# A change to a kernel

A Trainium2 kernel in raw Bass. Each change is traced through the code before it is run; then its result is given, and at the end why.

## The inputs

The reference program's inputs, by name, type and shape:

~~~text
x: float32 [16, 256, 256]
ctx_1024: float32 [16, 256, 256]
mask_BxS2_bk1: bool [16, 256]
L0_attn_A: float32 [64, 64]
L0_attn_Bm: float32 [256, 64]
L0_attn_W_imp: float32 [256, 64]
L0_attn_W_router: float32 [64, 256]
L0_attn_compress: float32 [64, 256, 128]
L0_attn_K: float32 [8192, 128]
L0_attn_V: float32 [8192, 256]
L0_xattn_Wq: float32 [256, 1024]
L0_xattn_Wkv: float32 [256, 2048]
L0_xattn_Wo: float32 [1024, 256]
L0_xattn_bo: float32 [256]
L0_ffn_controller: float32 [256, 32, 4]
L0_ffn_f1: float32 [256, 32, 4, 32]
L0_ffn_bias: float32 [32, 4, 32]
L0_ffn_f2: float32 [32, 4, 32, 256]
~~~

## The kernel

This version passes the check below. Parts that the changes do not touch are left out, as marked.

~~~python
from contextlib import ExitStack
import numpy as np
import concourse.bass as bass
from concourse import mybir
F32 = mybir.dt.float32
F32R = mybir.dt.float32r
U32 = mybir.dt.uint32
U8 = mybir.dt.uint8
ALU = mybir.AluOpType
ACT = mybir.ActivationFunctionType
AX = mybir.AxisListType.X
P = 128
B, S, D = 16, 256, 256
KT = D // P
TT = S // P
SD = 64
NC = 64
R = 128
NK = 8192
TOPK = 8
KW = 1024
H, DH = 16, 64
INNER = H * DH
NP = H // 2
# ... lines 25 to 27 left out
NG = B * S // GT
NT = B * S // P
NQ = SLOTS // 4
RAD = 16
EPS = 1e-5
K_SCALE = float(R) ** -0.5
# ... lines 34 to 40 stand in the diff
CH = 2048
NCH = NK // CH
PER = CH // CB
SCORES = NK // CB
# ... lines 45 to 49 left out
def turn_jobs(c):
# ... lines 51 to 56 left out
    if cross:
        jobs += [("Q", c, j) for j in range(4)]
    if prep:
        jobs += [("q", c + 2, 0)]
    if cross:
        jobs += [("PV", c, j) for j in range(NP // 2)]
# ... lines 63 to 69 left out
JOB = {key: n for n, key in enumerate(key for c in range(-3, B + 1) for key in turn_jobs(c))}
def build(nc, x, xT, xTs, ctxT, mcol, A, AT, BmT, WimpT, WrT, comp, KmT, V, Wq, Wk, Wv, Wo, bo, ctrl, f1, fb, f2,
          ident, eye2, spread, tie, cidx, out):
    rsc = nc.dram_tensor("den_scratch", [4, 2, 4, S], F32, kind="Internal").ap()
    scd = nc.dram_tensor("shared_compress", [B * KT, P * R], F32, kind="Internal").ap()
    x2d = nc.dram_tensor("x2_scratch", [B * S, D], F32, kind="Internal").ap()
    with ExitStack() as ctx:
        names = {}
        def sem(name):
            if name not in names:
                names[name] = ctx.enter_context(nc.semaphore(name))
            return names[name]
        def sb(stack, name, shape, dt=F32):
            return stack.enter_context(nc.sbuf_tensor(name, shape, dt))
        def ps(name, cols):
            return ctx.enter_context(nc.psum_tensor(name, [P, cols], F32))
        big = ps("score_bank", 4 * CB)
        side = ps("side_bank", 4 * CB)
        simb = side[:, 0:2 * CB]
        scp = [big[:, 0:2 * CB], big[:, 2 * CB:4 * CB]]
        sp_ = [simb[:, 0:CB], simb[:, CB:2 * CB]]
# ... lines 91 to 93 left out
        pp = [side[:, (2 + i) * CB:(3 + i) * CB] for i in range(2)]
        scb = [scp[0][:, 0:CB], scp[0][:, CB:2 * CB], scp[1][:, 0:CB]]
        den = scp[1][:, CB:CB + S]
        idn = sb(ctx, "identity", [P, P])
        neghalf = sb(ctx, "neghalf", [P, 2])
        main = ctx.enter_context(ExitStack())
        kh = sb(main, "keysT_hi", [P, NK], F32R)
        raw = main.enter_context(ExitStack())
        kraw = sb(raw, "keysT_raw", [P, NK])
        wraw = sb(raw, "comp_then_wqkv_raw", [P, 2, 3, KT, INNER])
        raw.close()
        kl = sb(main, "keysT_lo", [P, NK], F32R)
        wh, wl = sb(main, "wqkv_hi", [P, 3, KT, INNER], F32R), sb(main, "wqkv_lo", [P, 3, KT, INNER], F32R)
        wo = sb(main, "wo", [P, NP, D])
# ... lines 108 to 112 left out
        xt = sb(main, "xT_in", [P, KT, S])
# ... lines 114 to 116 left out
        pw = sb(pre, "A_pow", [P, RAD + 1, SD])
        qw = sb(pre, "A16_pow", [P, RAD + 1, SD])
        tpw = [sb(pre, f"AT_pow{i}", [SD, 2 * SD]) for i in range(8)]
        bmt = sb(pre, "Bm_T", [P, P])
        wit = sb(pre, "Wimp_T", [SD, D])
        wrt = sb(pre, "Wrouter_T", [P, KT, NC])
        ba = sb(pre, "Bm_A_pow", [P, KT, RAD, SD])
        gt = sb(pre, "scan_partial", [P, B, RAD])
        ht = sb(pre, "h_final_T", [SD, B])
        hm = sb(pre, "h_proj_diag", [P, KT, B, 32])
        impe = sb(pre, "importance", [P, S])
        imx = sb(pre, "imp_small", [P, 4])
        rte = sb(pre, "router_exp", [P, NT, NC])
        rmx = sb(pre, "router_max", [P, NT])
        rsm = sb(pre, "router_sum", [P, NT])
        rrc = sb(pre, "router_recip", [P, NT])
        uwd = sb(pre, "token_weight_diag", [P, TT, B * B])
# ... lines 134 to 137 left out
        cst = sb(pre, "comp_stage", [P, CH])
        scs = xs[:, 0, :, :, :].rearrange("p h b s -> p (h b s)")
        xs_step = xs[:, :, :, :, :].rearrange("p k h b (i n) -> p k h i b n", n=RAD)
        comp_at = [wraw[:, g // 3, g % 3, :, :].rearrange("p k c -> p (k c)") for g in range(6)]
# ... lines 142 to 147 stand in the diff
        cv = sb(work, "cand_val", [P, TT, NCH * 8])
        ci = sb(work, "cand_idx", [P, TT, NCH * 8], U32)
        cf = sb(work, "cand_idx_f", [P, NCH * 8])
        v8 = sb(work, "top_val", [P, TT, TOPK])
        p8 = sb(work, "top_pos", [P, TOPK], U32)
        eq = sb(work, "pos_onehot", [P, TOPK, NCH * 8])
        i8 = sb(work, "top_idx", [P, TT, TOPK], U32)
        nb = sb(work, "neg_max", [P, TT])
        w8 = sb(work, "top_weight", [P, TT, TOPK])
        wsum = sb(work, "weight_sum", [P, TT, 2])
        vg = sb(work, "v_rows", [P, TOPK, D])
        acc = sb(work, "x_sum", [P, TT, D])
        st = sb(work, "ln_stats", [P, TT, 6])
        ag = sb(work, "ln_aggr", [P, TT, 2])
        ve = sb(work, "ln_var", [P, TT])
        rs = sb(work, "ln_rstd", [P, TT])
        st2 = sb(work, "ln2_stats", [P, TT, 6])
        ag2 = sb(work, "ln2_aggr", [P, TT, 2])
        ve2 = sb(work, "ln2_var", [P, TT])
        rs2 = sb(work, "ln2_rstd", [P, TT])
        x1 = [sb(work, f"x1_{i}", [P, TT, D]) for i in range(2)]
        x1h = sb(work, "x1T_hi", [P, KT, S], F32R)
        shared = work.enter_context(ExitStack())
        rden = sb(shared, "den_recip", [P, S])
        shared.close()
# ... lines 173 to 180 stand in the diff
        exl = ctx.enter_context(ExitStack())
        xall = sb(exl, "x2_all", [P, B, 2, D])
        pma = sb(exl, "permT_all", [P, B * S])
# ... lines 184 to 192 left out
        dtt = sb(exl, "dispatchedT", [P, NT, KT, SLOTS, 4])
# ... lines 194 to 202 left out
        rs3 = [sb(d3, f"rstd3_{u}", [P, 1]) for u in range(U)]
        d3.close()
# ... lines 205 to 210 stand in the diff
        x2_g = x2d.rearrange("(j t p) d -> p j t d", p=P, t=2)
        f2_t = f2.rearrange("(j i) p d -> j p i d", i=2)
        out_t = out.rearrange("(n p) d -> n p d", p=P)
        block = ctx.enter_context(nc.Block())
        def need(eng, name, v):
            if v > 0:
                eng.wait_ge(sem(name), v)
        def job_bank(key):
            return pp[JOB[key] % 2]
        def job_free(eng, key):
            need(eng, f"proj_free{JOB[key] % 2}", JOB[key] // 2)
# ... lines 222 to 245 left out
        rt_bank = [sp_[0], sp_[1], bank4[:, 0, :], bank4[:, 2, :]]
        tr_bank = [bank4[:, 1, :], bank4[:, 3, :], sp_[0], sp_[1]]
        WCHUNKS = [(w, n, k) for n, w in ((2, Wv), (1, Wk), (0, Wq)) for k in range(KT)]
        @block.sync
        def _(sp):
            sp.dma_start(pw[:, 1, :], A).then_inc(sem("A_in"), 16)
            sp.dma_start(tpw[0][:, :], AT).then_inc(sem("A_in"), 16)
            sp.dma_start(bmt[:, :], BmT).then_inc(sem("bmt_in"), 16)
# ... lines 254 to 273 stand in the diff
                if 0 <= m < B:
                    need(sp, "ctx_lo", m)
                    sp.dma_start(ct[:, :, :], ctxT[:, :, m * S:(m + 1) * S]).then_inc(sem("ct_in"), 16)
# ... lines 277 to 282 left out
                if 0 < a + 1 < B:
                    if a >= 0:
                        job_full(sp, ("q", a, 0))
                    sp.dma_start(xt[:, :, :], xT[:, :, (a + 1) * S:(a + 2) * S]).then_inc(sem("xt_in"), 16)
# ... lines 287 to 297 left out
                for h in range(2):
                    n = 2 * c + h
                    if 0 <= c < B and n < 2 * B - 1:
# ... lines 301 to 303 left out
                        need(sp, "sim_full", NP * c + 4 * h + 4)
                        for o in range(2):
                            sp.dma_start(kt[64 * o:64 * o + 64, 4 * h:4 * h + 4, :],
                                         rsc[n % 4, o].unsqueeze(0).to_broadcast([64, 4, S])).then_inc(sem(f"rb_in{h}"), 16)
# ... lines 308 to 310 left out
            for n in range(NT):
                need(sp, "out_done", n + 1)
                sp.dma_start(out_t[n], xall[:, n // 2, n % 2, :]).then_inc(sem(f"out_stored{n % 4}"), 16)
            for u in range(4):
                sp.wait_ge(sem(f"out_stored{u}"), 16 * NT // 4)
        @block.tensor
        def _(pe):
            def mm(o, l, r, start=True, stop=True):
                return nc.tensor.matmul(o, l, r, start=start, stop=stop, skip_group_check=True)
            def mm3(o, lh, ll, rh, rl, first, last):
# ... lines 321 to 329 stand in the diff
                    pe.wait_ge(sem("pow_evac"), r)
                src, n = (pw, 1 << r) if r < 4 else (qw, 1 << (r - 4))
                m = 7 if r == 7 else n
                last = mm(scp[r % 2][:, 0:m * SD], tpw[r][:, :],
                          src[0:SD, 1:1 + m, :].rearrange("p a b -> p (a b)"))
                if r < 7:
                    last = mm(scp[r % 2][0:SD, 512:512 + 2 * SD], src[0:SD, n, :], tpw[r][:, :])
                last.then_inc(sem("pow_pe"), 1)
            def bm_powers(hf):
                for k in range(KT):
                    r = slice(k * SD, (k + 1) * SD)
                    last = mm((sp_, pp)[hf][k][:, :], bmt[r, :], pw[r, 8 * hf:8 * hf + 8, :].rearrange("p a b -> p (a b)"))
                last.then_inc(sem("ba_pe"), 1)
            def router(n):
                h, b0 = n // 2, n % 2 * 8
                for k in range(KT):
                    for o in range(2):
                        last = mm(rt_bank[n][o * NC:(o + 1) * NC, :], wrt[:, k, :], xs[:, k, h, b0 + o:b0 + 8:2, :],
                                  start=(k == 0), stop=(k == KT - 1))
                last.then_inc(sem("router_pe"), 1)
            def router_transpose(n):
                pe.wait_ge(sem("router_evac"), n + 1)
                for i in range(4):
# ... lines 353 to 398 stand in the diff
                    for c in range(4):
# ... lines 400 to 417 stand in the diff
            pe.wait_ge(sem("pre_dve"), PRE_DVE["nd_done"])
            for g in range(NG_SC):
                pe.wait_ge(sem(f"comp_in{g}"), 16)
                if g >= 4:
                    pe.wait_ge(sem(("sc_act", "sc_dve")[g % 2]), (g - 4) // 2 + 1)
                for c in range(4):
# ... lines 424 to 432 stand in the diff
                n, batch, tile, r = score_block(c, e)
                if not 0 <= batch < B:
                    return
# ... lines 436 to 441 stand in the diff
            def project(key, weight, cols, rh, rl):
                job_free(pe, key)
                for o in range(2):
                    cs = slice(cols + o * P, cols + (o + 1) * P)
                    for k in range(KT):
                        last = mm3(job_bank(key)[:, o * S:(o + 1) * S], wh[:, weight, k, cs], wl[:, weight, k, cs],
                                   rh[:, k, :], rl[:, k, :], k == 0, k == KT - 1)
                last.then_inc(full(key), 1)
            def x1_transpose(batch, tile):
                need(pe, "x1_done", TT * batch + tile + 1)
                need(pe, "exp_done", H * batch + tile - 1)
                for k in range(KT):
                    last = nc.tensor.transpose(sp_[tile][:, k * P:(k + 1) * P],
                                               x1[batch % 2][:, tile, k * P:(k + 1) * P], idn[:, :])
                last.then_inc(sem("x1T_pe"), 1)
            def sims(c, p):
                if p % 2 == 0:
                    job_done(pe, ("K", c, p // 2))
                    job_done(pe, ("Q", c, p // 2))
                need(pe, "exp_done", H * c + 2 * p)
                for k in range(KT):
                    for o in range(2):
                        r = slice(64 * o, 64 * o + 64)
                        last = mm(sp_[o][:, k * S:(k + 1) * S], kt[r, p, k * P:(k + 1) * P], qt[r, p, :])
                last.then_inc(sem("sim_full"), 1)
            def values(c, j):
# ... lines 468 to 471 left out
                job_free(pe, key)
                for p in (2 * j, 2 * j + 1):
                    need(pe, "clip_done", H * c + 2 * p + 2)
                    for k in range(KT):
                        for o in range(2):
                            h = 2 * p + o
                            last = mm(job_bank(key)[64 * o:64 * o + 64, (p % 2) * S:(p % 2 + 1) * S],
# ... lines 479 to 481 left out
            def denominators(c, h):
                need(pe, "rden_done", 2 * c + h)
                for j in range(2):
                    for k in range(KT):
                        for q in range(4):
                            last = mm(den[32 * q:32 * q + 32, :], sel[:, j, :],
# ... lines 488 to 490 left out
            def shared_q(batch):
                key = ("q", batch, 0)
                need(pe, "xt_in", 16 * (batch + 1))
                need(pe, "sct_in", 16 * (batch + 1))
                job_free(pe, key)
                for k in range(KT):
                    last = mm(job_bank(key)[:, 0:S], sct[:, k, :], xt[:, k, :], k == 0, k == KT - 1)
                last.then_inc(full(key), 1)
            def x2_transpose(j):
# ... lines 500 to 502 left out
                for t in range(2):
                    for k in range(KT):
                        last = nc.tensor.transpose(scb[0][:, (2 * k + t) * P:(2 * k + t + 1) * P],
                                                   xall[:, j, t, k * P:(k + 1) * P], idn[:, :])
                last.then_inc(sem("x2T_pe"), 1)
            def logit(j, bank):
# ... lines 509 to 511 left out
                for k in range(KT):
                    last = mm(bank, ctr[:, k, :], xbt[j % 2][:, k, :, :].rearrange("p t s -> p (t s)"), k == 0, k == KT - 1)
# ... lines 514 to 520 left out
            def project_v(batch, j):
                key, tile, hf = ("V", batch, j), j // 2, j % 2
                job_free(pe, key)
                for k in range(KT):
                    tc, cs = slice(tile * P, (tile + 1) * P), slice(hf * 512, (hf + 1) * 512)
# ... lines 526 to 531 stand in the diff
                shared_q(1)
                for e in range(12, 20):
# ... lines 534 to 548 left out
                x1_transpose(0, 0)
                for e in range(4):
# ... lines 551 to 557 stand in the diff
                for e in range(4, 8):
                    score(0, e)
                project(("Q", 0, 2), 0, 4 * P, x1h, x1l)
                sims(0, 0)
                project(("Q", 0, 3), 0, 6 * P, x1h, x1l)
                for e in range(8, 12):
                    score(0, e)
            for c in TURNS:
# ... lines 566 to 580 left out
                for tile in range(TT):
                    if out and p < B - 1:
# ... lines 583 to 585 left out
                        job_free(pe, key)
                        for n in range(NP):
                            last = mm(job_bank(key)[:, 0:D], qt[:, n, tile * P:(tile + 1) * P], wo[:, n, :],
                                      start=(n == 0), stop=(n == NP - 1))
# ... lines 590 to 600 left out
                if cross:
                    need(pe, "x1_lo", TT * (c + 1))
# ... lines 603 to 687 left out
            def inter_transpose(n):
                need(pe, "inter_evac", n - 2)
                for g in range(4):
                    for k in range(KT):
                        c0 = g * D + k * P
                        last = nc.tensor.transpose(set2[n % 3][:, c0:c0 + P], dtt[:, n, k, :, g], idn[:, :])
                last.then_inc(sem("inter_pe"), 1)
            def collect(n):
                need(pe, "inter_evac", n + 1)
                need(pe, "sum3", n - 1)
                for g in range(4):
                    t0 = n * P + GT * g
                    last = mm(pp[n % 2][GT * g:GT * (g + 1), 0:D], pma[:, t0:t0 + GT], it_[n % NI][:, g, :])
                last.then_inc(sem("comb_pe"), 1)
# ... lines 702 to 722 left out
            for n in range(-1, NT):
# ... lines 724 to 735 left out
                if n + 2 < NT:
                    last = perm_transpose(n + 2)
                if n == XN:
                    need(pe, "x2_done", B)
                    for t in range(2):
                        for k in range(KT):
                            last = nc.tensor.transpose(set4[0][:, 1 + 2 * t, D + k * P:D + (k + 1) * P],
                                                       xall[:, B - 1, t, k * P:(k + 1) * P], idn[:, :])
                if n == XN + 3:
                    for k in range(KT):
                        last = mm(set4[1][:, 3, D:2 * D], ctr[:, k, :],
                                  xbt[(B - 1) % 2][:, k, :, :].rearrange("p t s -> p (t s)"), k == 0, k == KT - 1)
                last.then_inc(sem(f"disp_pe{n % 2}"), 1)
            pe.wait_ge(sem("disp_act"), NT + 2)
            pe.wait_ge(sem("disp_dve"), NT)
# ... lines 751 to 754 left out
                if j >= 0:
                    expert_out(j)
# ... lines 757 to 767 stand in the diff
                             (idn[:, :], ident)):
                act.dma_start(dst, src).then_inc(sem("small_in"), 16)
            def key_hi(n):
                act.wait_ge(sem(f"k_in{n}"), 16)
                nc.scalar.copy(kh[:, n * KW:(n + 1) * KW], kraw[:, n * KW:(n + 1) * KW]).then_inc(sem("k_hi"), 1)
            def router_exp(n):
                act.wait_ge(sem("router_sub"), n + 1)
                nc.scalar.activation(rte[:, 8 * n:8 * n + 8, :], rte[:, 8 * n:8 * n + 8, :], ACT.Exp)\
                    .then_inc(sem("router_exp"), 1)
# ... lines 777 to 789 stand in the diff
            for dst, src in ((bob[:, :], bo), (cix[:, :, :], cidx), (mcu[:, :, :], mcol)):
                act.dma_start(dst, src).then_inc(sem("main_const"), 16)
# ... lines 792 to 805 stand in the diff
                act.wait_ge(sem("sc_pe"), g + 1)
                nc.scalar.copy(scs[:, g * 512:(g + 1) * 512], bank4[:, g % 4, :]).then_inc(sem("sc_act"), 1)
# ... lines 808 to 816 left out
            def score_out(c, e):
# ... lines 818 to 824 left out
                nc.scalar.copy(srow[n // PER % 2][:, i * CB:(i + 1) * CB], scb[n % 3]).then_inc(sem("score_evac"), 1)
            def x1_hi(batch, tile):
                need(act, "x1T_pe", TT * batch + tile + 1)
                nc.scalar.copy(x1h[:, :, tile * P:(tile + 1) * P],
                               sp_[tile][:, 0:D].rearrange("p (k s) -> p k s", k=KT)).then_inc(sem("x1_hi"), 1)
            def exps(c, p):
                need(act, "sim_full", NP * c + p + 1)
                for o in range(2):
                    i = H * c + 2 * p + o
                    need(act, "den_full", (i - NEX) // 8 + 1)
                    nc.scalar.activation(ex[i % NEX][:, :, :].rearrange("p k s -> p (k s)"), sp_[o][:, :],
                                         ACT.Exp, scale=A_SCALE).then_inc(sem("exp_done"), 1)
            def heads_out(key, to):
                job_full(act, key)
                nc.scalar.copy(to, job_bank(key)[:, :]).then_inc(free(key), 1)
# ... lines 840 to 846 left out
            def keys_out(c, j):
                heads_out(("K", c, j), kt[:, 2 * j:2 * j + 2, :].rearrange("p a s -> p (a s)"))
            def queries_out(c, j):
                heads_out(("Q", c, j), qt[:, 2 * j:2 * j + 2, :].rearrange("p a s -> p (a s)"))
            def v_out(batch, j):
                heads_out(("V", batch, j), vv[:, j // 2, 512 * (j % 2):512 * (j % 2) + 512])
            def q_out(batch):
                key = ("q", batch, 0)
                job_full(act, key)
                nc.scalar.copy(qth[batch % 2][:, :], job_bank(key)[:, 0:S]).then_inc(sem("q_hi"), 1)
# ... lines 857 to 896 left out
                    score_out(0, e)
                weights8(1, 0)
# ... lines 899 to 904 stand in the diff
                for j in range(4):
                    if c == 0:
# ... lines 907 to 936 left out
                for j in range(NP // 2):
# ... lines 938 to 940 left out
                    if cross and j:
                        heads_out(("PV", c, j - 1), qt[:, 2 * j - 2:2 * j, :].rearrange("p a s -> p (a s)"))
# ... lines 943 to 986 left out
            for n in range(-2, NT):
# ... lines 988 to 991 left out
                if n + 2 < NT:
# ... lines 993 to 1006 left out
            for n in range(NT):
                inter_out(n)
        @block.vector
        def _(dve):
            def after(name, ins, n):
                ins.then_inc(sem(name), 1)
                dve.wait_ge(sem(name), n)
            after("v_const", nc.vector.memset(hm[:, :, :, :], 0.0), 1)
            after("v_const", nc.vector.memset(neghalf[:, :], -0.5), 2)
            after("v_const", nc.vector.memset(nd[:, :, :], 0.0), 3)
            after("v_const", nc.vector.memset(uwd[:, :, :], 0.0), 4)
            def power(r):
                dve.wait_ge(sem("pow_pe"), r + 1)
                dst, n = (pw, 1 << r) if r < 4 else (qw, 1 << (r - 4))
                m = 7 if r == 7 else n
                last = nc.vector.tensor_copy(dst[:, n + 1:n + 1 + m, :].rearrange("p a b -> p (a b)"),
                                             scp[r % 2][:, 0:m * SD])
                if r < 7:
                    last = nc.vector.tensor_copy(tpw[r + 1][:, :], scp[r % 2][0:SD, 512:512 + 2 * SD])
                if r == 3:
                    last = nc.vector.tensor_copy(qw[:, 1, :], scp[r % 2][:, 7 * SD:8 * SD])
                last.then_inc(sem("pow_evac"), 1)
            def router(n):
                dve.wait_ge(sem("routerT_pe"), n + 1)
                src = tr_bank[n].rearrange("p (g n) -> p g n", n=NC)
                after("router_max", nc.vector.tensor_reduce(rmx[:, 8 * n:8 * n + 8], src, AX, ALU.max), n + 1)
                nc.vector.tensor_tensor(rte[:, 8 * n:8 * n + 8, :], src,
                                        rmx[:, 8 * n:8 * n + 8].unsqueeze(2).to_broadcast([P, 8, NC]),
                                        ALU.subtract).then_inc(sem("router_sub"), 1)
            def router_sum(n):
# ... lines 1037 to 1048 stand in the diff
            for k in range(KT):
# ... lines 1050 to 1077 stand in the diff
            after("nw_chain", nc.vector.reciprocal(nws[:, 2:3], nws[:, 1:2]), 3)
            for o in range(2):
                last = nc.vector.tensor_scalar(nwd[:, o, :], pp[0][0:B, 0:NC], nws[:, 2:3], None, ALU.mult)
            last.then_inc(sem("pre_dve"), 1)
            dve.wait_ge(sem("pre_pe"), PRE_PE["nwT_pe"])
            for k in range(KT):
                last = nc.vector.tensor_copy(nd[k * NC:(k + 1) * NC, :, k], pp[1][k * NC:(k + 1) * NC, 0:B])
            last.then_inc(sem("pre_dve"), 1)
# ... lines 1086 to 1092 stand in the diff
            for j in range(2):
                last = nc.vector.memset(sel[:, j, 16 * j:16 * j + 16], 1.0)
            last.then_inc(sem("main_ready"), 1)
# ... lines 1096 to 1100 left out
            def candidates(c, s, between=None):
                g = NCH * TT * c + 2 * NCH + AHEAD // PER + s
                batch, tile, i = g // (NCH * TT), g // NCH % TT, g % NCH
                if not 0 <= batch < B:
                    return
                cs = slice(8 * i, 8 * i + 8)
# ... lines 1107 to 1113 stand in the diff
                own(nc.vector.max(v8[:, tile, :], cv[:, tile, :]))
                nc.vector.tensor_scalar(nb[:, tile:tile + 1], v8[:, tile, 0:1], -K_SCALE, None, ALU.mult)
                own(nc.vector.max_index(p8[:, :], v8[:, tile, :], cv[:, tile, :]))
                nc.vector.tensor_tensor(cf[:, :], ci[:, tile, :], cix[:, 0, :], ALU.add)
                own(nc.vector.tensor_tensor(eq[:, :, :], cix[:, 1, :].unsqueeze(1).to_broadcast([P, TOPK, NCH * 8]),
                                            p8[:, :].unsqueeze(2).to_broadcast([P, TOPK, NCH * 8]), ALU.is_equal))
                own(nc.vector.tensor_tensor(eq[:, :, :], eq[:, :, :],
                                            cf[:, :].unsqueeze(1).to_broadcast([P, TOPK, NCH * 8]), ALU.mult))
                with nc.allow_low_precision(reason="one index below 2^24 and zeros: exact"):
                    nc.vector.tensor_reduce(i8[:, tile, :], eq[:, :, :], AX, ALU.add).then_inc(sem("idx_done"), 1)
            def value_sum(batch, tile, ks):
                if ks[0] == 0:
                    need(dve, "w8_exp", TT * batch + tile + 1)
                    own(nc.vector.reciprocal(wsum[:, tile, 1:2], wsum[:, tile, 0:1]))
                    own(nc.vector.tensor_scalar(w8[:, tile, :], w8[:, tile, :], wsum[:, tile, 1:2], None, ALU.mult))
                    need(dve, f"xn_in{tile}", 16 * (batch + 1))
                    need(dve, "vg_in", 16 * TOPK * (TT * batch + tile + 1))
                for k in ks:
                    own(nc.vector.scalar_tensor_tensor(acc[:, tile, :], vg[:, k, :], w8[:, tile, k:k + 1],
                                                       acc[:, tile, :], ALU.mult, ALU.add))
                if ks[-1] == TOPK - 1:
                    own(nc.vector.bn_stats(st[:, tile, :], acc[:, tile, :]))
                    own(nc.vector.bn_aggr(ag[:, tile, :], st[:, tile, :]))
                    nc.vector.tensor_scalar(ve[:, tile:tile + 1], ag[:, tile, 1:2], EPS, None, ALU.add)\
                        .then_inc(sem("sum_done"), 1)
            def value_norm(batch, tile):
                need(dve, "rstd1", TT * batch + tile + 1)
                need(dve, "x2_stored", 16 * min(batch - 1, NS))
                nc.vector.tensor_scalar(x1[batch % 2][:, tile, :], acc[:, tile, :], ag[:, tile, 0:1],
                                        rs[:, tile:tile + 1], ALU.subtract, ALU.mult).then_inc(sem("x1_done"), 1)
            def x1_lo(batch, tile):
                need(dve, "x1_hi", TT * batch + tile + 1)
                need(dve, "rden_stored", 16 * 2 * batch)
# ... lines 1147 to 1152 stand in the diff
                need(dve, "rden_stored", 16 * n)
                nc.vector.reciprocal(rden[:, :], den).then_inc(sem("rden_done"), 1)
            def x2_norm(batch):
                need(dve, "rstd2", batch + 1)
                z = x1[batch % 2]
                for tile in range(TT):
                    to = z[:, tile, :] if batch < NS else xall[:, batch, tile, :]
                    last = nc.vector.tensor_scalar(to, z[:, tile, :], ag2[:, tile, 0:1],
                                                   rs2[:, tile:tile + 1], ALU.subtract, ALU.mult)
                last.then_inc(sem("x2_done"), 1)
            def residual2(batch, tile, z):
                key = ("WO", batch, tile)
                job_full(dve, key)
                nc.vector.tensor_tensor(z[:, tile, :], job_bank(key)[:, 0:D], z[:, tile, :], ALU.add)\
                    .then_inc(free(key), 1)
            def perm(j, bank):
# ... lines 1169 to 1171 left out
                src = bank.rearrange("p (g t) -> p g t", t=GT)
                after("logits", nc.vector.tensor_tensor(lg[:, :, :], src,
                                                        tiet[:, :].unsqueeze(1).to_broadcast([P, 8, GT]), ALU.add), j + 1)
                own(nc.vector.tensor_reduce(mx[:, :], lg[:, :, :], AX, ALU.max))
                after("perm_done", nc.vector.tensor_tensor(
# ... lines 1177 to 1183 left out
            for c in TURNS:
# ... lines 1185 to 1187 left out
                if cross and c:
                    value_sum(c, 1, range(TOPK))
                    x1_lo(c, 0)
                    value_norm(c, 1)
                candidates(c, 0)
# ... lines 1193 to 1196 left out
                if c > 0 and cross:
                    x1_lo(c, 1)
# ... lines 1199 to 1203 left out
                candidates(c, 1)
# ... lines 1205 to 1210 left out
                candidates(c, 2)
                select(c, (3,))
                if prep:
                    key = ("q", a, 0)
                    need(dve, "q_hi", a + 1)
                    nc.vector.tensor_tensor(qtl[a % 2][:, :], job_bank(key)[:, 0:S],
# ... lines 1217 to 1219 left out
                candidates(c, 3)
                select(c, (4, 5))
                if mid and c:
                    value_sum(m, 0, range(TOPK))
                candidates(c, 4)
                if c == 0:
                    value_sum(m, 0, range(TOPK))
# ... lines 1227 to 1229 left out
                if mid:
                    merge(m, 1)
                    value_norm(m, 0)
                candidates(c, 5)
# ... lines 1234 to 1236 left out
                if c == B - 1:
                    job_done(dve, ("PV", c, 2))
                    job_done(dve, ("PV", c, 3))
                    for i in range(2):
                        hs = slice(4 + 2 * i, 6 + 2 * i)
                        need(dve, "spread_pe", i + 1)
                        nc.vector.tensor_tensor(qt[:, hs, :], qt[:, hs, :],
                                                sp_[i].rearrange("p (a s) -> p a s", s=S), ALU.mult).then_inc(sem("ot_last"), 1)
# ... lines 1245 to 1253 stand in the diff
                need(dve, "ffn2_pe", q // 2 - 1)
                nc.vector.tensor_scalar(hb[q % 4][:, :], pp[q % 2][:, 0:NG], fbt[:, q:q + 1], 0.0, ALU.add, ALU.max)\
# ... lines 1256 to 1263 left out
            def residual(n):
# ... lines 1265 to 1267 left out
                after("sum3", nc.vector.tensor_tensor(z, pp[n % 2][:, 0:D], z, ALU.add), n + 1)
# ... lines 1269 to 1271 left out
            def norm3(n):
# ... lines 1273 to 1276 left out
                nc.vector.tensor_scalar(z, z, ag3[u][:, 0:1], rs3[u][:, :], ALU.subtract,
                                        ALU.mult).then_inc(sem("out_done"), 1)
            for n in range(NT):
# ... lines 1280 to 1293 left out
            for n in range(NT + 2):
                if n < NT:
# ... lines 1296 to 1299 left out
        def _(pool):
            for n in range(NK // KW):
                pool.wait_ge(sem("k_hi"), n + 1)
                ks = slice(n * KW, (n + 1) * KW)
                nc.gpsimd.tensor_tensor(kl[:, ks], kraw[:, ks], kh[:, ks].bitcast(F32), ALU.subtract)\
                    .then_inc(sem("k_lo"), 1)
# ... lines 1306 to 1400 left out
        "xT": tiled(x.T),
# ... lines 1402 to 1437 left out
~~~

## The check

Each version is built for the chip and then run in the instruction-level simulator with its race detector on. The run must end, and the outputs must be finite and agree with the reference within bounds. A version can fail by a data race, a semaphore race, a deadlock, NaN or inf, wrong values, a read of memory that it has not written, or a refusal by the build. The simulator fills memory that was never written with NaN and refuses most reads of bytes that still belong to an earlier tile.

## Change 1, to the kernel above

~~~diff
--- before.py
+++ after.py
@@ -34,7 +34,7 @@
 A_SCALE = float(DH) ** -0.5
 E_LO, E_HI = float(np.exp(np.float32(-5.0))), float(np.exp(np.float32(5.0)))
 PRE_PE = {k: n + 1 for n, k in enumerate(("scan1", "scan2", "hproj", "imp_pe", "impT_pe", "nw_pe", "nwT_pe"))}
-PRE_DVE = {k: n + 1 for n, k in enumerate(("scan1_evac", "scan2_evac", "hm_evac", "imp_max", "imp_sm", "uw_done",
+PRE_DVE = {k: n + 1 for n, k in enumerate(("scan1_evac", "scan2_evac", "hm_evac", "imp_max", "imp_sm", "uw0", "uw1",
                                            "nw_done", "nd_done"))}
 NG_SC = 8
 CB = 512
@@ -142,6 +142,8 @@
         comp_at += [cst[:, :], wo[:, :, :].rearrange("p n d -> p (n d)")]
         pre.close()
         work = main.enter_context(ExitStack())
+        kt = sb(work, "kT", [P, NP, S])
+        qt = sb(work, "qT_heads", [P, NP, S])
         qth = [sb(work, f"qT_hi{i}", [P, S], F32R) for i in range(2)]
         qtl = [sb(work, f"qT_lo{i}", [P, S], F32R) for i in range(2)]
         srow = [sb(work, f"score_row{i}", [P, CH]) for i in range(2)]
@@ -173,8 +175,6 @@
         x1l = sb(work, "x1T_lo", [P, KT, S], F32R)
         ct = sb(work, "ctxT_in", [P, KT, S])
         cth, ctl = sb(work, "ctx_hi", [P, KT, S], F32R), sb(work, "ctx_lo", [P, KT, S], F32R)
-        kt = sb(work, "kT", [P, NP, S])
-        qt = sb(work, "qT_heads", [P, NP, S])
         vv = sb(work, "v", [P, KT, INNER])
         ex = [sb(work, f"exp{i}", [P, KT, S]) for i in range(NEX)]
         main.close()
@@ -205,6 +205,7 @@
         V_rows = V
         scd_v = scd.rearrange("(b k) (p r) -> b p k r", k=KT, r=R)
         scd_st = scd.rearrange("q (o g c w) -> o c q g w", o=2, g=4, c=4)
+        scd_b0 = scd.rearrange("q (o g c w) -> o q c g w", o=2, g=4, c=4)[1]
         xn_v = x.rearrange("(b t p) d -> b t p d", p=P, t=TT)
         rsc_v = rsc.rearrange("n o (j e) s -> n e o j s", j=2, e=2)
         x2_v = x2d.rearrange("(b t p) d -> b p t d", p=P, t=TT)
@@ -254,20 +255,27 @@
             for q in range(4):
                 h, bs = q // 2, slice(q % 2 * 8, q % 2 * 8 + 8)
                 sp.dma_start(xs[:, :, h, bs, :], xTs[:, :, h, bs, :]).then_inc(sem(f"xs_in{q}"), 16)
+            sp.dma_start(xt[:, :, :], xT[:, :, 0:S]).then_inc(sem("xt_in"), 16)
             for g in range(NG_SC):
                 sp.dma_start(comp_at[g], comp[:, g * CH:(g + 1) * CH]).then_inc(sem(f"comp_in{g}"), 16)
-            for half in range(2):
-                sp.wait_ge(sem("sc_act"), 2 * half + 2)
-                sp.wait_ge(sem("sc_dve"), 2 * half + 2)
+            def store_rows(half, r0, done):
                 for c in range(4):
-                    sp.dma_start(scd_st[half, c], scs[32 * c:32 * c + 32, half * CH:(half + 1) * CH])\
-                        .then_inc(sem("sc_stored"), 16)
-            sp.dma_start(xt[:, :, :], xT[:, :, 0:S]).then_inc(sem("xt_in"), 16)
-            sp.wait_ge(sem("sc_stored"), 16 * NG_SC)
+                    sp.dma_start(scd_st[half, c][r0:], scs[32 * c + r0:32 * c + 32, half * CH:(half + 1) * CH])\
+                        .then_inc(sem(done), 16)
+            sp.wait_ge(sem("sc_act"), 2)
+            sp.wait_ge(sem("sc_dve"), 2)
+            store_rows(0, 0, "sc0_stored")
+            sp.wait_ge(sem("sc_act"), 4)
+            sp.wait_ge(sem("sc_dve"), 4)
+            for k in range(KT):
+                sp.dma_start(scd_b0[k], scs[k:P:32, CH:2 * CH]).then_inc(sem("sc0_stored"), 16)
+            sp.wait_ge(sem("sc0_stored"), 16 * 6)
             sp.dma_start(sct[:, :, :], scd_v[0]).then_inc(sem("sct_in"), 16)
+            store_rows(1, KT, "sc_stored")
             for n, (w, i, k) in enumerate(WCHUNKS):
                 sp.dma_start(wraw[:, 1, i, k, :], w[:, k * INNER:(k + 1) * INNER]).then_inc(sem(f"w_in{n}"), 16)
             sp.dma_start(wo[:, :, :], Wo).then_inc(sem("wo_in"), 16)
+            sp.wait_ge(sem("sc_stored"), 16 * 4)
             sp.wait_ge(sem("main_ready"), 1)
             for c in TURNS:
                 m, a, p = c + 1, c + 2, c - 1
@@ -321,9 +329,9 @@
                 mm(o, lh, rh, start=first, stop=False)
                 mm(o, lh, rl, start=False, stop=False)
                 return mm(o, ll, rh, start=False, stop=last)
-            def warm(n):
+            def warm(n, bank):
                 for _ in range(n):
-                    mm(pp[0][:, 0:P], hm[:, 0, 0:4, :].rearrange("p b m -> p (b m)"),
+                    mm(bank[:, 0:P], hm[:, 0, 0:4, :].rearrange("p b m -> p (b m)"),
                        hm[:, 1, 0:4, :].rearrange("p b m -> p (b m)"))
             def power(r):
                 if r:
@@ -353,46 +361,52 @@
                     last = nc.tensor.transpose(tr_bank[n][:, i * P:(i + 1) * P], rtT[:, n, i * P:(i + 1) * P], idn[:, :])
                 last.then_inc(sem("routerT_pe"), 1)
             pe.wait_ge(sem("v_const"), 1)
-            warm(6)
+            warm(6, pp[0])
             pe.wait_ge(sem("A_in"), 32)
-            for r in range(4):
-                power(r)
-                warm(1 + r // 2)
-            pe.wait_ge(sem("bmt_in"), 16)
+            power(0)
+            warm(1, pp[0])
+            power(1)
             pe.wait_ge(sem("small_in"), 16 * 5)
-            power(4)
-            bm_powers(0)
-            power(5)
-            bm_powers(1)
-            power(6)
-            pe.wait_ge(sem("ba_evac"), 2)
             pe.wait_ge(sem("xs_in0"), 16)
             router(0)
-            power(7)
+            power(2)
+            warm(1, pp[0])
+            power(3)
             pe.wait_ge(sem("xs_in1"), 16)
             router(1)
+            def scan(steps):
+                for i in steps:
+                    for k in range(KT):
+                        last = mm(pp[0][k * SD:(k + 1) * SD, 0:B * RAD], ba[:, k, RAD - 1 - i, :],
+                                  xs_step[:, k, i // 8, i % 8, :, :], start=(i == 0), stop=(i == RAD - 1))
+                return last
+            pe.wait_ge(sem("bmt_in"), 16)
+            pe.wait_ge(sem("pow_evac"), 4)
+            bm_powers(1)
+            pe.wait_ge(sem("router_evac"), 2)
+            bm_powers(0)
+            power(4)
+            power(5)
             pe.wait_ge(sem("ba_evac"), 4)
-            pe.wait_ge(sem("xs_in2"), 16)
-            pe.wait_ge(sem("xs_in3"), 16)
-            for i in range(RAD):
-                for k in range(KT):
-                    last = mm(pp[0][k * SD:(k + 1) * SD, 0:B * RAD], ba[:, k, RAD - 1 - i, :],
-                              xs_step[:, k, i // 8, i % 8, :, :], start=(i == 0), stop=(i == RAD - 1))
-            last.then_inc(sem("pre_pe"), 1)
+            for q in range(2, 4):
+                pe.wait_ge(sem(f"xs_in{q}"), 16)
+            scan(range(0, 8))
+            power(6)
+            scan(range(8, RAD)).then_inc(sem("pre_pe"), 1)
+            power(7)
+            router_transpose(0)
+            router(2)
+            router_transpose(1)
+            pe.wait_ge(sem("pre_dve"), PRE_DVE["scan1_evac"])
             pe.wait_ge(sem("pow_evac"), 8)
-            router(2)
-            router_transpose(0)
-            pe.wait_ge(sem("pre_dve"), PRE_DVE["scan1_evac"])
             for j in range(RAD):
                 last = mm(pp[1][0:SD, 0:B], qw[:, RAD - 1 - j, :], gt[:, :, j], start=(j == 0), stop=(j == RAD - 1))
             last.then_inc(sem("pre_pe"), 1)
-            router(3)
             pe.wait_ge(sem("pre_dve"), PRE_DVE["scan2_evac"])
             for k in range(KT):
                 last = mm(pp[1][:, 32 + k * B:32 + (k + 1) * B], wit[:, k * P:(k + 1) * P], ht[:, :])
             last.then_inc(sem("pre_pe"), 1)
-            router_transpose(1)
-            router_transpose(2)
+            router(3)
             pe.wait_ge(sem("pre_dve"), PRE_DVE["hm_evac"])
             for j in range(4):
                 for k in range(KT):
@@ -400,18 +414,21 @@
                         b = 4 * c + j
                         last = mm(pp[0][32 * c:32 * c + 32, 0:S], hm[:, k, b, :], xs[:, k, :, b, :],
                                   start=(j == 0 and k == 0), stop=(j == 3 and k == KT - 1))
+                if j < 2:
+                    router_transpose(2 + j)
             last.then_inc(sem("pre_pe"), 1)
-            router_transpose(3)
+            warm(5, pp[1])
             pe.wait_ge(sem("pre_dve"), PRE_DVE["imp_sm"])
             for t in range(TT):
                 last = nc.tensor.transpose(pp[1][:, t * P:(t + 1) * P], impe[:, t * P:(t + 1) * P], idn[:, :])
             last.then_inc(sem("pre_pe"), 1)
-            pe.wait_ge(sem("pre_dve"), PRE_DVE["uw_done"])
             for t in range(TT):
+                pe.wait_ge(sem("pre_dve"), PRE_DVE[f"uw{t}"])
                 for b in range(B):
                     last = mm(pp[0][0:B, 0:NC], uwd[:, t, b * B:(b + 1) * B], rte[:, t * B + b, :],
                               start=(t == 0 and b == 0), stop=(t == TT - 1 and b == B - 1))
             last.then_inc(sem("pre_pe"), 1)
+            warm(3, pp[1])
             pe.wait_ge(sem("pre_dve"), PRE_DVE["nw_done"])
             nc.tensor.transpose(pp[1][:, 0:B], nwd[:, :, :].rearrange("p o n -> p (o n)"), idn[0:B, 0:B])\
                 .then_inc(sem("pre_pe"), 1)
@@ -424,9 +441,9 @@
                     last = mm(bank4[32 * c:32 * c + 32, g % 4, :], nd[:, :, :].rearrange("p b k -> p (b k)"),
                               comp_at[g][:, c * 512:(c + 1) * 512])
                 last.then_inc(sem("sc_pe"), 1)
+            warm(22, pp[1])
             pe.wait_ge(sem("sc_act"), 4)
             pe.wait_ge(sem("sc_dve"), 4)
-            pe.wait_ge(sem("k_lo"), NK // KW)
             pe.wait_ge(sem("main_const"), 16 * 3)
             pe.wait_ge(sem("main_ready"), 1)
             def score(c, e):
@@ -436,6 +453,8 @@
                 if tile == 0 and r == 0:
                     job_done(pe, ("q", batch, 0))
                 need(pe, "score_evac", n - 2)
+                if batch == 0 and tile == 0:
+                    need(pe, "k_lo", r * CB // KW + 1)
                 kc, tc = slice(r * CB, (r + 1) * CB), slice(tile * P, (tile + 1) * P)
                 hi, lo = qth[batch % 2][:, tc], qtl[batch % 2][:, tc]
                 mm3(scb[n % 3], hi, lo, kh[:, kc], kl[:, kc], True, True).then_inc(sem("score_full"), 1)
@@ -526,6 +545,10 @@
                     last = mm3(job_bank(key)[:, :], cth[:, k, tc], ctl[:, k, tc], wh[:, 2, k, cs],
                                wl[:, 2, k, cs], k == 0, k == KT - 1)
                 last.then_inc(full(key), 1)
+            def fill(n):
+                job_free(pe, ("Q", 0, 0))
+                for _ in range(n):
+                    mm(job_bank(("Q", 0, 0))[:, 0:P], idn[:, :], idn[:, :])
             def ramp():
                 for e in range(12):
                     score(-1, e)
@@ -551,7 +574,9 @@
                     score(0, e)
                 project(("K", 0, 2), 1, 4 * P, cth, ctl)
                 project(("K", 0, 3), 1, 6 * P, cth, ctl)
+                fill(10)
                 x1_transpose(0, 1)
+                fill(7)
                 need(pe, "x1_lo", TT)
                 for j in range(2):
                     project(("Q", 0, j), 0, 2 * j * P, x1h, x1l)
@@ -757,11 +782,13 @@
             busy(5)
             unit_done(pe, NQ - 2)
             unit_done(pe, NQ - 1)
-            for n in range(-2, NT):
-                if n + 2 < NT:
-                    inter_transpose(n + 2)
-                if n >= 0:
-                    collect(n)
+            for n in range(-2, NT, 2):
+                for i in range(2):
+                    if n + 2 < NT:
+                        inter_transpose(n + 2 + i)
+                for i in range(2):
+                    if n >= 0:
+                        collect(n + i)
         @block.scalar
         def _(act):
             for dst, src in ((pw[:, 0, :], eye2), (qw[:, 0, :], eye2), (wrt[:, :, :], WrT), (wit[:, :], WimpT),
@@ -777,13 +804,13 @@
             def router_out(n):
                 act.wait_ge(sem("router_pe"), n + 1)
                 nc.scalar.copy(rtT[:, n, :], rt_bank[n]).then_inc(sem("router_evac"), 1)
-            for hf in range(2):
-                act.wait_ge(sem("ba_pe"), hf + 1)
+            router_out(0)
+            router_out(1)
+            for n, hf in enumerate((1, 0)):
+                act.wait_ge(sem("ba_pe"), n + 1)
                 for k in range(KT):
                     nc.scalar.copy(ba[:, k, 8 * hf:8 * hf + 8, :].rearrange("p a b -> p (a b)"), (sp_, pp)[hf][k][:, :])\
                         .then_inc(sem("ba_evac"), 1)
-            router_out(0)
-            router_out(1)
             act.wait_ge(sem("xs_in3"), 16)
             for n in range(NK // KW):
                 act.dma_start(kraw[:, n * KW:(n + 1) * KW], KmT[:, n * KW:(n + 1) * KW]).then_inc(sem(f"k_in{n}"), 16)
@@ -792,14 +819,14 @@
             key_hi(0)
             router_out(2)
             router_exp(0)
+            router_exp(1)
             router_out(3)
             key_hi(1)
-            router_exp(1)
             router_exp(2)
+            router_exp(3)
             act.wait_ge(sem("pre_dve"), PRE_DVE["imp_max"])
             nc.scalar.activation(impe[:, :], pp[0][:, 0:S], ACT.Exp, bias=imx[:, 0:1], accum_out=imx[:, 1:2])\
                 .then_inc(sem("imp_exp"), 1)
-            router_exp(3)
             for n in range(2, NK // KW):
                 key_hi(n)
             for g in range(0, NG_SC, 2):
@@ -899,6 +926,8 @@
             for c in TURNS:
                 m, a = c + 1, c + 2
                 cross, mid, prep = (0 <= b < B for b in (c, m, a))
+                if c == -1:
+                    act.wait_ge(sem("sc_stored"), 16 * 4)
                 if c == -1:
                     ramp()
                     continue
@@ -1037,12 +1066,14 @@
                 dve.wait_ge(sem("router_exp"), n + 1)
                 nc.vector.tensor_reduce(rsm[:, 8 * n:8 * n + 8], rte[:, 8 * n:8 * n + 8, :], AX, ALU.add)\
                     .then_inc(sem("router_sum"), 1)
-            for r in range(8):
+            for r in range(7):
                 power(r)
             dve.wait_ge(sem("pre_pe"), PRE_PE["scan1"])
             nc.vector.tensor_copy(gt[:, :, :].rearrange("p b j -> p (b j)"), pp[0][:, 0:B * RAD])\
                 .then_inc(sem("pre_dve"), 1)
+            power(7)
             router(0)
+            router(1)
             dve.wait_ge(sem("pre_pe"), PRE_PE["scan2"])
             nc.vector.tensor_copy(ht[:, :], pp[1][0:SD, 0:B]).then_inc(sem("pre_dve"), 1)
             dve.wait_ge(sem("pre_pe"), PRE_PE["hproj"])
@@ -1050,28 +1081,32 @@
                 last = nc.vector.tensor_copy(hm[:, k, :, :].rearrange("p (c j) m -> p c (j m)", j=4)[:, :, 0:4 * 32:33],
                                              pp[1][:, 32 + k * B:32 + (k + 1) * B].rearrange("p (c j) -> p c j", j=4))
             last.then_inc(sem("pre_dve"), 1)
-            router(1)
-            router(2)
+            def token_weights(t):
+                dve.wait_ge(sem("pre_pe"), PRE_PE["impT_pe"])
+                nc.vector.tensor_tensor(
+                    uwd[:, t, 0:B * B:B + 1].rearrange("p (c j) -> p c j", j=4),
+                    rrc[:, t * B:(t + 1) * B].rearrange("p (c j) -> p c j", j=4),
+                    pp[1][:, t * P:(t + 1) * P].rearrange("p (c m) -> p c m", c=4)[:, :, 0:4], ALU.mult)\
+                    .then_inc(sem("pre_dve"), 1)
+            def router_recip(t):
+                dve.wait_ge(sem("router_sum"), 2 * t + 2)
+                after("router_rec", nc.vector.reciprocal(rrc[:, t * B:(t + 1) * B], rsm[:, t * B:(t + 1) * B]), t + 1)
             router_sum(0)
             router_sum(1)
+            router_recip(0)
+            router(2)
+            router(3)
+            router_sum(2)
             dve.wait_ge(sem("pre_pe"), PRE_PE["imp_pe"])
             nc.vector.tensor_reduce(imx[:, 0:1], pp[0][:, 0:S], AX, ALU.max, negate=True)\
                 .then_inc(sem("pre_dve"), 1)
-            router(3)
+            router_sum(3)
             dve.wait_ge(sem("imp_exp"), 1)
             after("imp_rec", nc.vector.reciprocal(imx[:, 2:3], imx[:, 1:2]), 1)
             nc.vector.tensor_scalar(impe[:, :], impe[:, :], imx[:, 2:3], None, ALU.mult).then_inc(sem("pre_dve"), 1)
-            router_sum(2)
-            router_sum(3)
-            dve.wait_ge(sem("router_sum"), 4)
-            after("router_rec", nc.vector.reciprocal(rrc[:, :], rsm[:, :]), 1)
-            dve.wait_ge(sem("pre_pe"), PRE_PE["impT_pe"])
-            for t in range(TT):
-                last = nc.vector.tensor_tensor(
-                    uwd[:, t, 0:B * B:B + 1].rearrange("p (c j) -> p c j", j=4),
-                    rrc[:, t * B:(t + 1) * B].rearrange("p (c j) -> p c j", j=4),
-                    pp[1][:, t * P:(t + 1) * P].rearrange("p (c m) -> p c m", c=4)[:, :, 0:4], ALU.mult)
-            last.then_inc(sem("pre_dve"), 1)
+            router_recip(1)
+            token_weights(0)
+            token_weights(1)
             dve.wait_ge(sem("pre_pe"), PRE_PE["nw_pe"])
             after("nw_chain", nc.vector.tensor_reduce(nws[:, 0:1], pp[0][0:B, 0:NC], AX, ALU.add), 1)
             after("nw_chain", nc.vector.tensor_scalar(nws[:, 1:2], nws[:, 0:1], 1e-8, None, ALU.add), 2)
@@ -1086,7 +1121,6 @@
             for g in range(1, NG_SC, 2):
                 dve.wait_ge(sem("sc_pe"), g + 1)
                 nc.vector.tensor_copy(scs[:, g * 512:(g + 1) * 512], bank4[:, g % 4, :]).then_inc(sem("sc_dve"), 1)
-            dve.wait_ge(sem("sc_stored"), 16 * NG_SC)
             dve.wait_ge(sem("main_const"), 16 * 3)
             nc.vector.tensor_scalar(ub[:, :, :], mcu[:, :, :], E_HI, E_LO, ALU.mult, ALU.max)
             after("sel_done", nc.vector.memset(sel[:, :, :], 0.0), 1)
@@ -1107,7 +1141,7 @@
                 need(dve, "score_evac", PER * (g + 1))
                 own(nc.vector.max(cv[:, tile, cs], srow[g % 2][:, :]))
                 if between is not None:
-                    x1_lo(between, 1)
+                    between()
                 nc.vector.max_index(ci[:, tile, cs], cv[:, tile, cs], srow[g % 2][:, :]).then_inc(sem("cand_done"), 1)
             def merge(batch, tile):
                 need(dve, "cand_done", NCH * (TT * batch + tile + 1))
@@ -1147,6 +1181,9 @@
                 ts = slice(tile * P, (tile + 1) * P)
                 nc.vector.tensor_tensor(x1l[:, :, ts], sp_[tile][:, 0:D].rearrange("p (k s) -> p k s", k=KT),
                                         x1h[:, :, ts].bitcast(F32), ALU.subtract).then_inc(sem("x1_lo"), 1)
+            def first_sum():
+                value_sum(0, 1, range(TOPK))
+                value_norm(0, 1)
             def den_inverse(c, h):
                 n = 2 * c + h
                 need(dve, "den_full", n + 1)
@@ -1245,9 +1282,9 @@
                 candidates(c, 6)
                 if c == -1:
                     x1_lo(m, 0)
-                    value_sum(m, 1, range(TOPK))
-                    value_norm(m, 1)
-                candidates(c, 7, m if c == -1 else None)
+                candidates(c, 7, first_sum if c == -1 else None)
+                if c == -1:
+                    x1_lo(m, 1)
                 select(c, (12, 13))
             def hidden(q):
                 need(dve, "ffn1_pe", q + 1)
~~~

### Trace

1. Hunks in order.
 - `PRE_DVE`: `uw_done` becomes `uw0`, `uw1`.
 - `kt`, `qt` move to the front of `work`.
 - `scd_b0` is a new view of `scd`.
 - Sync: `xt` loads earlier; half-1 stores are split into `sc0_stored` (rows 0, 1) and `sc_stored` (the rest); the W loads start sooner.
 - Tensor: `warm(n, bank)` in `pp[0]`/`pp[1]`; powers, routers, `bm_powers`, scan and transposes reordered; `k_lo` waited per score; `fill` in the ramp; `inter_transpose`/`collect` in pairs.
 - Scalar: `router_out`, `ba`, `router_exp` reordered; wait on `sc_stored` at `c == -1`.
 - Vector: `power(7)` and the router work reordered; `token_weights`, `router_recip`; `sc_stored` wait removed; `first_sum` inside `candidates(c, 7)`.

2. `pre_dve` counts. Increments in code order: `gt` 1, `ht` 2, `hm` 3, `imx` max 4, `impe` scale 5, `token_weights(0)` 6, `token_weights(1)` 7, `nwd` 8, `nd` 9. The enumeration gives the same numbers.

3. Powers. `power(0)` and `power(1)` use `scp[0]` and `scp[1]`; `power(r)` waits `pow_evac >= r`, so evacuation r-2 has freed the bank pair. `power(3)` leaves `pw[9:17]` and `qw[:, 1]`. `bm_powers(1)` reads `pw[r, 8:16]` after `pow_evac` 4. It writes `pp[0]`, `pp[1]`; `bm_powers(0)` writes `sp_` after `router_evac` 2, which frees routers 0 and 1. Scalar waits `ba_pe` 1 for hf=1, then 2 for hf=0: matched. `ba_evac` reaches 2*2 = 4 before the scan.

4. Does `power(6)` between the scan halves spoil the open sums? The scan accumulates in `pp[0]`, k=0 in partitions 0-63 and k=1 in 64-127. The Trainium skill says a first matmul clears bits only in its own bank and quadrants. `power(6)` writes `big`, so the sums survive. Vector does powers 0..6 before waiting on `scan1`, and PE needs only `pow_evac` 6 there: no cycle.

5. Router banks. `router_transpose(0)` writes bank 1 of `big`, last used by `power(6)`; PE waited `pow_evac` 7 inside `power(7)`. `router(2)` uses bank 0, freed by the same wait. `router_transpose(1)` uses bank 3, last used by `power(5)`. `power(7)` writes only bank 2, because `r < 7` skips its second part; `router(3)` enters bank 2 after `pow_evac` 8. Transposes 2 and 3 use `sp_[0]`, `sp_[1]`, free since `ba_evac` 4, and do not share `pp[0]` with the open importance sum.

6. Cycle test there. PE at j=1 needs `router_evac` 4. Scalar reaches `router_out(3)` after `router_exp(0)` and `router_exp(1)`, which need `router_sub` 2. Vector does `router(0)` and `router(1)` before waiting for `scan2`, and their transposes precede scan2 on PE. `router_exp(2)`, `(3)` need Vector's `router(2)`, `(3)`, ahead of its `imp_pe` wait. `router_sum(3)` needs `router_exp` 4, which Scalar issues before waiting `imp_max`. Closed.

7. Token weights. `router_recip(0)` waits `router_sum` 2 and `after` waits the result; `router_recip(1)` waits 4. PE reads `uwd[:, 0]` at `pre_dve` 6 into `pp[0]` while Vector reads `pp[1]` for t=1: different banks.

8. `warm` targets. `warm(5, pp[1])` follows `hm_evac`, so the projection has been read. `warm(3, pp[1])` follows `uw1`, so the transposes have been read. `warm(22, pp[1])` follows `nd_done`. The operand `hm` is zeroed (`v_const` 1) and later finite.

9. `warm(22)` reads `hm`, a `pre` tile, after the last `sc_pe`. Can a `work` tile overwrite it unordered? By sizes `hm` lies near `x1l`, `ct` and `cth`. Sync first loads `ct` at m=0, c=-1. `shared_q(1)` in the ramp needs `xt_in` 32, and the second `xt` load occurs at a=0, so `TURNS` holds c=-2. In that turn Sync executes `job_full(sp, ("q", a, 0))` with a=0, a job PE issues after the warm matmuls. The skill says matmuls complete in program order. Scalar and Vector writers there follow PE results too. Closed by that `job_full`.

10. Shared rows. `scd_st[half, c][r0:]` has 32-r0 rows, as does `scs[32c+r0:32c+32]`. `scs[k:P:32, CH:2*CH]` has partitions k, 32+k, 64+k, 96+k and 2048 columns; `scd_b0[k]` is `[4 c, 4 g, 512]`, same order, with the partition step in dim 0. Rows 0 and 1 are batch 0 (q = 2b+k). `sc0_stored` receives 4+2 DMAs = 96, the value awaited, so `sct` reads complete rows. `store_rows(1, KT)` writes rows 2..31, disjoint from that read. W and `wo` overwrite `comp_at[3..5]` and `[7]` after `sc_act` 4 and `sc_dve` 4, which imply all eight `sc_pe`.

11. Vector no longer waits for the stores. `scs` is the first 4096 floats of an `xs` partition, 16 KiB; `kt`+`qt` are 8+8 KiB. If `xs` heads `pre` (that line is left out), they cover exactly `scs`, and `qth`, `qtl`, `srow` start past it. Scalar is the first writer of `kt`/`qt` and waits `sc_stored` 64; Sync issues those four DMAs only after `sc0_stored` 96, so both groups are covered. The `ct` load follows Sync's own wait.

12. `kt`/`qt` also move under tiles of `exl`, whose layout is partly left out. Whether an early `exl` write lands on a live `qt` cannot be settled from the printed lines.

13. Keys. Scores of batch 0, tile 0 wait `r*512//1024 + 1`: r=0 gives 1, r=7 gives 4, r=15 gives 8. kh of a chunk precedes its `k_lo` because Pool waits `k_hi`. Later tiles follow r=15 on PE.

14. `first_sum`. Vector now waits the score count of `candidates(-1, 7)` before `x1_done` 2. PE needs `x1_done` 2 for `x1_transpose(0, 1)`. In the passing order that score wait also came before `x1_lo(0, 1)`, and PE issues no scores between `x1_transpose(0, 1)` and `need(pe, "x1_lo", TT)`, so the scores are issued in time. Scalar's evacuation order in the ramp is left out. Old Vector order already put `x1_lo(0, 0)` before `sum_done` 2, so Scalar must pass `x1_hi(0, 0)` first, after most of those scores. `max_index` still follows an `own` wait on `max`; `x1_lo(m, 1)` runs right after.

15. `fill` waits `job_free` of Q(0,0), the same count its projection awaits; its bank is overwritten with start afterwards. Only Scalar's K evacuation sitting behind `x1_hi(0, 1)` would hang it; that order is left out.

16. Tail pairs: trip n=-2 does T0, T1; n=0 does T2, T3 (`inter_evac` 1), C0, C1; n=30 does C30, C31. T(n+3) needs `inter_evac` n+1, and collects through n-1 are already issued, enough for any `NI` of at least 1. `collect(n+1)` needs `sum3` n, which follows earlier collects. No cycle.

17. No fault follows from the printed lines. The remaining doubt is Scalar's hidden ramp order and the hidden `exl` overlay. The riskiest new access is the write of `kt`/`qt` over `scs`, closed by `act.wait_ge(sem("sc_stored"), 16 * 4)` together with Sync's `sc0_stored` wait. The forecast is a pass.

Verdict before the run: it passes the check (chance of passing: 72 in 100).

### Result

The version passed the check. It also gave the right result on a Trainium2 chip.

## Why change 1 passed

A near version failed with a data race:

~~~text
PsumBankConflict: PSUM bank conflict (core 0): PE WRITE(side_bank) and the earlier DVE READ(side_bank) both use PSUM bank 4, partitions 0-31, and nothing orders them: the earlier instruction is DVE instruction #109 and engine PE is only synchronized with DVE instructions through #108.
Prior Instruction I-12631 : DVE TensorTensor wait:S[x1_hi]>=1 out=[dt.float32r@x1T_lo_set:[[512, 128], [256, 2], [1, 128]]] in=[dt.float32@side_bank_set:[[2048, 128], [1, 256]], dt.float32@x1T_hi_set:[[512, 128], [256, 2], [1, 128]]] op=AluOpType.subtract  update:S[x1_lo]++1
[cut]
~~~

From that version to this one:

~~~diff
--- before.py
+++ after.py
@@ -547,6 +547,7 @@
                 last.then_inc(full(key), 1)
             def fill(n):
+                job_free(pe, ("Q", 0, 0))
                 for _ in range(n):
-                    mm(sp_[0][:, 2 * P:3 * P], idn[:, :], idn[:, :])
+                    mm(job_bank(("Q", 0, 0))[:, 0:P], idn[:, :], idn[:, :])
             def ramp():
                 for e in range(12):
~~~

The delicate new access is `fill`: PE writes placed while the other engines still drain the ramp. In this version it runs `job_free(pe, ("Q", 0, 0))` and writes `job_bank(("Q", 0, 0))[:, 0:P]`, one of `pp`, which start two banks into `side`. The wait is the one the projection of that key makes before using the bank, so earlier jobs there have been read out. That projection starts with `start=True`, so the filler values vanish.

The near version wrote `sp_[0][:, 2 * P:3 * P]` with no wait. `sp_[0]` is the first bank of `side`, the message's bank 4. DVE #109 is `x1_lo(0, 0)`: it waits `x1_hi` 1 and reads columns 0 to 255 of that bank. The filler took columns 256 to 383, so no byte was shared, yet the bank was. PE was synchronized only through #108. The writer is likely `fill(10)`, since PE awaits the later `x1_done` of tile 1 before `fill(7)`.

The deciding rule, from the message and from the Trainium skill's PSUM page, is that a TensorE write and a VectorE read must be ordered per bank and quadrant, whatever the columns. The near version on a chip: not run.

The trace in hindsight. The forecast was right. Step 15 decided it: `fill` takes the same `job_free` count as the projection and its bank is overwritten with start. It did not ask what a filler in a bank still being read would do. Steps 9, 11, 14 and 15 rested partly on left-out lines: the contents of `TURNS`, the place of `xs` in `pre`, and Scalar's order in the ramp. The pass settles for the simulator the hang feared in steps 14 and 15 and the overlay doubt of step 12.

To carry over. When filler matmuls are added to a PE stream, check by bank, not by column, which engine may still be reading the target bank, and find the PE wait that covers that read.
